# Perceiver layer: cross-attention, self-attention and a gated channel-mixing feed-forward

A Trainium2 kernel in raw Bass, and a series of changes to it. Each change is traced through the code, then its result is given.

The kernel handles 64 batches in eight groups of eight, and each engine walks its own fixed list of jobs. SP loads tokens, context and weights; PE forms the query-key products, scores, weighted sums and projections in PSUM banks; ACT, DVE and Pool copy, split, mask and normalise them. The score and weighing products run on upper and lower parts of their operands, where the lower part is what the subtraction of the upper leaves. Buffers such as `c_hl`, `pr` and `cx_in` rotate by `j % 2` or `j % NCTX`, and PSUM banks such as `post` and `pre` serve several kinds of job in turn. Semaphores counted per group, batch and step order every write and read across the engines.

## The inputs

The reference program's inputs, by name, type and shape:

~~~text
x: float32 [64, 32, 256]
ctx_768: float32 [64, 257, 192]
mask_1x1xSxS2_bk0: bool [1, 1, 32, 257]
L0_xattn_ln_gamma: float32 [256]
L0_xattn_ln_beta: float32 [256]
L0_xattn_Wq: float32 [256, 1024]
L0_xattn_Wkv: float32 [192, 2048]
L0_xattn_Wo: float32 [1024, 256]
L0_xattn_bo: float32 [256]
L0_attn_ln_gamma: float32 [256]
L0_attn_ln_beta: float32 [256]
L0_attn_W_qkv: float32 [256, 768]
L0_attn_b_qkv: float32 [768]
L0_attn_W_proj: float32 [256, 256]
L0_attn_b_proj: float32 [256]
L0_ffn_W_r: float32 [256, 256]
L0_ffn_W_k: float32 [256, 256]
L0_ffn_W_v: float32 [256, 256]
L0_ffn_mu_r: float32 [256]
L0_ffn_mu_k: float32 [256]
~~~

## The kernel

This version passes the check below. Parts that the changes do not touch are left out, as marked.

~~~python
from contextlib import ExitStack
import concourse.bass as bass
from concourse import mybir
ALU = mybir.AluOpType
ACT = mybir.ActivationFunctionType
AX = mybir.AxisListType
F32 = mybir.dt.float32
F32R = mybir.dt.float32r
I32 = mybir.dt.int32
U8 = mybir.dt.uint8
P = 128
NB, NQ, DM = 64, 32, 256
NK, DC = 257, 192
NKF = 256
NH, DH = 16, 64
SH, SD = 16, 16
GB = 8
NG = NB // GB
TOK = GB * NQ
XT_TILES = TOK // P
HT = 4
NT = NH // HT
NPAIR = NH // 2
NCTX = 4
EPS = 1e-5
BIG = 3.0e38
MASKED = 1.0e30
EXP_MAX = -87.0
RSQRT_SEED = float(0x5F3759DF)
NEWTON = 3
QK = [("main", 0), ("tail", 0), ("main", 1), ("main", 2), ("tail", 1), ("main", 3)]
N_QK = 2 * len(QK)
FIRST_USE = {0: 10, 3: 12}
PE_ORDER = (
# ... lines 35 to 38 left out
ACT_ORDER = (
# ... lines 40 to 44 left out
DVE_ORDER = (
# ... lines 46 to 50 left out
POOL_ORDER = (
    "XB CT:1 N0:0 CT:2 N1:0 L0:0 L1:0 N0:1 N1:1 X1 L0:1 CT:3 L1:1 N0:2 N1:2 CT:4 L0:2 L1:2 N0:3 W0 N1:3 W1 L0:3 N0:4 "
    "CT:5 L1:3 N1:4 L0:4 CT:6 L1:4 N0:5 CT:7 N1:5 N0:6 LX L0:5 L1:5 KA N1:6 L0:6 N0:7 L1:6 YO N1:7 L0:7 L1:7 CT:0").split()
PE_CLOSING = (
    "OT0 OT1 WO0 WO1 T2 KT QT SC0 VR SC1 PT0 PT1 PV T4 PJ T3 FR FK FV").split()
ACT_CLOSING = (
    "OT0 OT1 T2 KT QT E0 E1 PT0 PT1 PV T4 T3 M0 EZ FK").split()
DVE_CLOSING = (
    "WO0 WO1 B0 B1 B2 B3 B4 KM0 KM1 SC0 KM2 KM3 VR SC1 SM0 SM1 PJ C0 C1 C2 C3 C4 M1 FR SG FV").split()
POOL_CLOSING = (
    "XB X1 W0 W1 KA YO").split()
SETUP = "WK0 Q0 WK1 F0 Q1 WK2 F1 Q2 WK3 F2 Q3".split()
SETUP_TRANSPOSES = [name for name in SETUP if name[0] != "Q"]
POST_NAMES = ("OT0", "OT1", "WO0", "WO1", "T2", "QT", "KT", "VR", "SC0", "SC1", "PT0", "PT1", "PV", "T4",
              "PJ", "T3", "FR", "FK", "FV")
PRE = ("XT", "Q0", "Q1", "Q2", "Q3")
FOR_PRE = PRE + ("A0", "A1", "A2", "A3", "A4") + tuple(f"K{n}" for n in range(N_QK))
OF_BATCH = ("CU", "CL", "U0", "U1", "L0", "L1", "CT", "S0", "S1", "S2", "S3", "R0", "R1", "N0", "N1", "P0", "P1", "AC")
ONCE = ("LV0", "LV1")
OF_GROUP = ("LX", "LT")
AUX = [f"CT{name[3:]}" if name[:2] == "CT" else "LT" for name in PE_ORDER if name[:2] in ("CT", "LT")]
AUX = ["CT0"] + [name for name in AUX if name != "CT0"]
CLOSING_NEEDS = {"WO0": ("OT0", "OT1"), "QT": ("T2",), "KT": ("T2",), "VR": ("T2",), "SC0": ("QT",), "PV": ("PT0", "PT1", "VR"), "T4": ("PV",),
                 "PJ": ("T4",)}
DVE_POST = ("WO0", "WO1", "VR", "SC0", "SC1", "PJ", "FR", "FV")
LOWER_ON_DVE = ("CL",)
LN_LINKS = 5 + 3 * NEWTON
def perceiver_layer(nc, x, ctx_in, mask, g1, be1, Wq, Wkv, Wo, bo, g2, be2, Wqkv, bqkv, Wproj, bproj,
                    Wr, Wk, Wv, mur, muk, out):
    with ExitStack() as es:
        def sb(name, shape, dt=F32):
            return es.enter_context(nc.sbuf_tensor(name, shape, dt))
        def sem(name):
            return es.enter_context(nc.semaphore(name))
        def psum(name):
            return es.enter_context(nc.psum_tensor(name, [P, 512], F32))
# ... lines 87 to 126 left out
        UPPER, TAILS, LOWER = slice(0, P), slice(P, 2 * DC - P), slice(2 * DC - P, 2 * DC)
# ... lines 128 to 174 left out
        OT_BANKS = {"OT0": (post, pre), "OT1": (aux, ac_main)}
        CLOSING_BANKS = [ac_tail, probT, score[0], score[1], post, pre, aux, ac_main]
# ... lines 177 to 182 left out
        x_in, xres_in, stored = sem("x_in"), sem("xres_in"), sem("stored")
        ctx_loaded = [sem(f"ctx_loaded{r}") for r in range(NCTX)]
        lv_ready, col_ready = sem("lv_ready"), sem("col_ready")
        values_full, values_copied, lvc_in = sem("values_full"), sem("values_copied"), sem("lvc_in")
# ... lines 187 to 189 left out
        post_copied = {"ScalarE": sem("post_copied_act"), "VectorE": sem("post_copied_dve")}
        qk_full, qk_upper, qk_split, ctx_upper, kM_ready = (sem(n) for n in ("qk_full", "qk_upper", "qk_split", "ctx_upper", "kM_ready"))
        scores_done, scores_masked, exp_done = sem("scores_done"), sem("scores_masked"), sem("exp_done")
        recip_done, probs_ready, lastp_ready = sem("recip_done"), sem("probs_ready"), sem("lastp_ready")
        probT_full, probT_copied = sem("probT_full"), sem("probT_copied")
        prob_upper, prob_lower = sem("prob_upper"), sem("prob_lower")
        c_upper, c_lower, tail_lower = sem("c_upper"), sem("c_lower"), sem("tail_lower")
        ac_done, acm_copied, act_copied = sem("ac_done"), sem("acm_copied"), sem("act_copied")
        ln_link = [sem(f"ln_link{n}") for n in range(3)]
# ... lines 199 to 206 left out
        def token_rows(t, g):
            return t[bass.ds(g * TOK, TOK), :].rearrange("(a p) c -> p a c", p=P)
        def after(eng, s, value):
            if isinstance(value, int) and value <= 0:
                return
            eng.wait_ge(s, value)
        def alone(eng):
            eng.sem_inc(waits_passed)
        def nth(jobs, name, g):
            return g * len(jobs) + list(jobs).index(name) + 1
        def in_order(mine, g):
            order, closing = mine
            return [name for name in (closing if g == NG - 1 else order) if name in POST_NAMES]
        def post_count(mine, name, g):
            jobs = in_order(mine, g)
            return g * len(jobs) + jobs.index(name) + 1
        PE_POST = (PE_ORDER, PE_CLOSING)
        ACT_POST = tuple([name for name in order if name not in DVE_POST] for order in (ACT_ORDER, ACT_CLOSING))
        DVE_POST_JOBS = tuple([name for name in order if name in DVE_POST] for order in (DVE_ORDER, DVE_CLOSING))
        def issued(name, g):
            return post_count(PE_POST, name, g)
        def copied(name, g):
            if g < 0:
                return post_copied["ScalarE"], 0
            if name in DVE_POST:
                return post_copied["VectorE"], post_count(DVE_POST_JOBS, name, g)
            return post_copied["ScalarE"], post_count(ACT_POST, name, g)
        def post_bank(name, g):
            if g == NG - 1:
                return CLOSING_BANKS[closing_place(name) % len(CLOSING_BANKS)]
            return post
        def ot_banks(name, g):
            if g == NG - 1:
                return OT_BANKS[name]
            return post, pre
        def closing_place(name):
            return [n for n in in_order(PE_POST, NG - 1) if n not in OT_BANKS].index(name)
        def closing_before(name):
            n = closing_place(name) - len(CLOSING_BANKS)
            if n >= 0:
                return [x for x in in_order(PE_POST, NG - 1) if x not in OT_BANKS][n]
            return {-4: "OT0", -3: "OT0", -2: "OT1", -1: "OT1"}.get(n)
        def stream(order, closing):
            for g in range(NG):
                for job in order:
                    name, _, j = job.partition(":")
                    if name in OF_BATCH:
                        own = g + 1 if job == "CT:0" else g
                    elif name in ONCE:
                        own = g if g == 0 else NG
                    elif name in OF_GROUP:
                        own = g
                    else:
                        own = g + 1 if name in FOR_PRE else g - 1
                    if 0 <= own < NG:
                        yield name, own, int(j) if j else None
            for name in closing:
                yield name, NG - 1, None
        def context_lower(eng, g, j):
            eng.wait_ge(c_upper, g * GB + j + 1)
            c, src = c_hl[j % 2], cx_in[j % NCTX]
            eng.tensor_tensor(c[:, :, DC:2 * P], src[:, :, P:DC], c[:, :, P:DC], ALU.subtract)
            eng.tensor_tensor(c[:, :, LOWER], src[:, :, 0:P], c[:, :, UPPER], ALU.subtract).then_inc(c_lower, 1)
        def prob_lower_part(eng, g, j, half):
            n = 2 * (g * GB + j) + half + 1
            eng.wait_ge(prob_upper, n)
            cut = slice(half * 256, (half + 1) * 256)
            eng.tensor_tensor(prT_l[:, :, cut], prT[:, :, cut], prT_h[:, :, cut], ALU.subtract).then_inc(prob_lower, 1)
        def lower_parts(eng, name, g, j, mine):
            if not mine:
                return
            if name == "CL":
                context_lower(eng, g, j)
            else:
                prob_lower_part(eng, g, j, int(name[1]))
        es.enter_context(nc.allow_non_contiguous_dma(reason="per-channel vectors, one element to a partition"))
        block = es.enter_context(nc.Block())
        N_WEIGHTS, N_STAGED_FFN, N_SMALL, N_SETUP, N_ZEROED = 8, 3, 7, 8, 4
        @block.sync
        def _(sp):
            def load_ctx(b, slot):
                rows = ctx_in[bass.ds(b, 1), 0:NKF, :].rearrange("o (k p) c -> p (o k) c", p=P)
                sp.dma_start(cx_in[slot][:, :, 0:DC], rows).then_inc(ctx_loaded[slot], 16)
                sp.dma_start(cx_in[slot][:, :, DC:256], rows[:, :, P:DC]).then_inc(ctx_loaded[slot], 16)
            def column(v):
                return v.rearrange("(k p) -> p k", p=P)
            sp.dma_start(xn[:], token_rows(x_rows, 0)).then_inc(x_in, 16)
            sp.dma_start(wq[:], Wq.rearrange("(k p) n -> p k n", p=P)).then_inc(wq_in, 16)
            sp.dma_start(wk_main, Wkv[0:P, 0:NH * DH]).then_inc(wk_staged, 16)
            sp.dma_start(wk_tail, Wkv[P:DC, 0:NH * DH]).then_inc(wk_staged, 16)
            sp.dma_start(left_in[:, 0:DC], ctx_in[:, NKF, :]).then_inc(wk_staged, 16)
            sp.dma_start(left_in[:, DC:256], ctx_in[:, NKF, P:DC]).then_inc(wk_staged, 16)
            for n, v in ((G1, g1), (B1, be1), (G2, g2), (B2, be2), (MUR, mur), (MUK, muk)):
                sp.dma_start(cols[:, n, :], column(v)).then_inc(small_in, 16)
# ... lines 301 to 303 left out
            for r in range(4):
                sp.dma_start(mraw[r * NQ:(r + 1) * NQ, :], mask[0, 0, :, :]).then_inc(mask_in, 16)
            for r in range(NCTX):
                load_ctx(r, r)
            wv_all = Wkv[:, NH * DH:2 * NH * DH]
            sp.dma_start(wvn[:], wv_all[0:P, :]).then_inc(weights_in, 16)
            tails = wv_all[P:DC, :].rearrange("c (n r d) -> c n r d", r=2, d=P)
            for r in range(2):
                sp.dma_start(wvt[r * 64:r * 64 + 64], tails[:, :, r, :]).then_inc(weights_in, 16)
# ... lines 313 to 317 left out
            def store(g):
                sp.wait_ge(y_ready, g + 1)
                sp.dma_start(token_rows(out_rows, g), yo[:]).then_inc(stored, 16)
            def load_residual(g):
                after(sp, y_ready, g)
                sp.dma_start(xb[:], token_rows(x_rows, g)).then_inc(xres_in, 16)
            def spread_last_values():
                sp.wait_ge(values_copied, 2)
                for h in range(NH):
                    row = ((h % 4) * 4 + h // 4) * GB
                    sp.dma_start(lvc[row:row + GB], last_values[:, h * DH:(h + 1) * DH]).then_inc(lvc_in, 16)
            def group(g, has_pre, has_post):
# ... lines 330 to 332 left out
                if has_post:
                    load_residual(g - 1)
                else:
                    spread_last_values()
                for j in range(GB if has_pre else GB - NCTX):
                    sp.wait_ge(ac_done, g * GB + j + 1)
                    load_ctx(g * GB + j + NCTX, j % NCTX)
                if has_post:
                    store(g - 1)
# ... lines 342 to 347 left out
        def _(pool):
# ... lines 349 to 359 left out
            def columns(b, name):
                after(pool, scores_done, (b - 1) * NT)
                alone(pool)
                r = int(name[2]) % 2
                pool.tensor_copy(cT_h[r][:, :, NKF], left_h[:, :, bass.ds(b, 1)].rearrange("p k o -> p (k o)"))
                pool.tensor_copy(cT_l[r][:, :, NKF], left_l[:, :, bass.ds(b, 1)].rearrange("p k o -> p (k o)")).then_inc(col_ready, 1)
            def spread_values(g):
                if g == 0:
                    pool.wait_ge(lvc_in, 16 * NH)
                after(pool, post_full, issued("OT1", g - 1))
                alone(pool)
                own = keep[:].rearrange("p t e -> p (t e)").unsqueeze(2).broadcast_to([P, 8, DH])
                mine = lvc[:, bass.ds(g, 1), :].broadcast_to([P, 8, DH])
                pool.tensor_tensor(lv[:].rearrange("p t e d -> p (t e) d"), mine, own, ALU.mult).then_inc(lv_ready, 1)
            def normalise(g, j, half):
                pool.wait_ge(recip_done, 2 * (g * GB + j) + half + 1)
                alone(pool)
                for t in (2 * half, 2 * half + 1):
# ... lines 378 to 409 left out
            def run():
                for name, g, j in stream(POOL_ORDER, POOL_CLOSING):
                    if name == "CT":
                        columns(g * GB + j, f"CT{j}")
                    elif name in ("N0", "N1"):
                        normalise(g, j, int(name[1]))
                    elif name == "LX":
                        spread_values(g)
                    elif name in ("CL", "L0", "L1"):
                        lower_parts(pool, name, g, j, name not in LOWER_ON_DVE)
                    else:
                        job(name, g)
            pool.wait_ge(setup_copied, N_SETUP)
# ... lines 423 to 427 left out
        def _(pe):
            def transposes(bank, src):
                for a in range(2):
                    for k in range(2):
                        last = pe.transpose(bank[:, k * TOK + a * P:k * TOK + (a + 1) * P], src[:, a, k * P:(k + 1) * P], ident[:])
                return last
            def pre_job(name, g):
                after(pe, pre_free, nth(PRE, name, g) - 1)
                if name == "XT":
                    after(pe, qk_split, g * N_QK)
                    after(pe, *copied("OT1", g - 2))
                    pe.wait_ge(ln_ready[0], g + 1)
                    last = transposes(pre, xn)
                else:
                    n = int(name[1])
                    for i in range(2):
                        for k in range(2):
                            last = pe.matmul(pre[:, i * TOK:(i + 1) * TOK], wq[:, k, (2 * n + i) * P:(2 * n + i + 1) * P],
                                             xnT[:, k, :], start=(k == 0), stop=(k == 1))
                last.then_inc(pre_full, 1)
            def qk_job(n, g):
                if n % 2:
                    return
                d = n // 2
                banks = qk_banks[d % 2]
                if d == 0:
                    after(pe, scores_masked, g * GB * NT)
                    pe.wait_ge(pre_free, nth(PRE, "Q3", g))
                if d == 1:
                    after(pe, *copied("FV", g - 2))
                    if g == 1:
                        pe.wait_ge(values_copied, 2)
                if d >= 2:
                    pe.wait_ge(qk_split, g * N_QK + n - 2)
                kind, at = QK[d]
                if kind == "main":
                    for i in range(2):
                        for e in range(2):
                            for c in range(2):
                                rows, cut, pair = slice(e * 64, e * 64 + 64), slice(c * 64, c * 64 + 64), 2 * at + i
                                last = pe.matmul(banks[e][cut, i * TOK:(i + 1) * TOK], nwk[rows, pair, cut], qT[rows, pair, :],
                                                 start=True, stop=True)
                            if i == 1:
                                last.then_inc(qk_full, 1)
                else:
                    for u in range(2):
                        for e in range(2):
                            for c in range(2):
                                rows, pair = slice(e * 64, e * 64 + 64), 4 * at + 2 * u + c
                                last = pe.matmul(banks[e][c * 64:c * 64 + 64, u * TOK:(u + 1) * TOK], nwkt[rows, pair, :], qT[rows, pair, :],
                                                 start=True, stop=True)
                            if u == 1:
                                last.then_inc(qk_full, 1)
            def aux_job(name, g):
                after(pe, aux_free, nth(AUX, name, g) - 1)
                if name[:2] == "CT":
                    j = int(name[2])
                    pe.wait_ge(ctx_loaded[j % NCTX], g * 32 * (GB // NCTX) + 32 * (j // NCTX + 1))
                    for m in range(2):
                        for k in range(2):
                            last = pe.transpose(aux[:, k * NKF + m * P:k * NKF + (m + 1) * P],
                                                cx_in[j % NCTX][:, m, k * P:(k + 1) * P], ident[:])
                else:
                    pe.wait_ge(lastp_ready, (g + 1) * GB)
                    last = pe.transpose(aux[0:NT * GB, 0:P], lastp[:].rearrange("p t b -> p (t b)"), ident[:])
                last.then_inc(aux_full, 1)
            def last_row_values(n):
                if n == 0:
                    pe.wait_ge(qk_split, N_QK)
                else:
                    pe.wait_ge(values_copied, 1)
                for r in range(2):
                    own = post[0:NB, :].rearrange("b (t r x) -> b t r x", r=2, x=P)[:, :, r, :]
                    main = wvn[:, n * 512:(n + 1) * 512].rearrange("p (t r x) -> p t r x", r=2, x=P)[:, :, r, :]
                    pe.matmul(own, left[:, 0, :], main, start=(r == 0), stop=False, skip_group_check=True)
                    last = pe.matmul(own, left[:, 1 + r, :], wvt[:, 2 * n:2 * n + 2, :], start=False, stop=True, skip_group_check=True)
                last.then_inc(values_full, 1)
            def scores(g, j, t):
                n = j * NT + t
                if j == 0 and t in FIRST_USE:
                    pe.wait_ge(qk_split, g * N_QK + FIRST_USE[t])
                if n >= 2:
                    pe.wait_ge(scores_masked, g * GB * NT + n - 1)
                if t == 0:
                    pe.wait_ge(aux_free, nth(AUX, f"CT{j}", g))
                    pe.wait_ge(col_ready, g * GB + j + 1)
                tile = slice(t * P, (t + 1) * P)
                c_h, c_l = cT_h[j % 2], cT_l[j % 2]
                products = [(qk_h, c_h[:, 0]), (qk_h, c_l[:, 0]), (qk_l, c_h[:, 0]), (qk_t, c_h[:, 1]), (qk_t, c_l[:, 1])]
                for i, (q, c) in enumerate(products):
                    last = pe.matmul(score[t % 2][:, 0:NK + 1], q[:, j, tile], c, start=(i == 0), stop=(i == len(products) - 1))
                last.then_inc(scores_done, 1)
            def prob_transposes(g, j, half):
                n = 2 * (g * GB + j) + half
                pe.wait_ge(probs_ready, n + 1)
                after(pe, probT_copied, n)
                for m in range(2):
                    for i in range(2):
                        last = pe.transpose(probT[:, m * 256 + i * P:m * 256 + (i + 1) * P],
                                            pr[j % 2][:, 2 * half + i, m * P:(m + 1) * P], ident[:])
                last.then_inc(probT_full, 1)
            def weigh(g, j):
                n = 2 * (g * GB + j) + 2
                after(pe, acm_copied, g * GB + j)
                after(pe, act_copied, g * GB + j)
                pe.wait_ge(c_lower, g * GB + j + 1)
                pe.wait_ge(prob_upper, n)
                c = c_hl[j % 2]
                for m in range(2):
                    pe.matmul(ac_main[:], c[:, m, UPPER], prT_h[:, m, :], start=(m == 0), stop=False)
                    pe.matmul(ac_main[:], c[:, m, LOWER], prT_h[:, m, :], start=False, stop=False)
                    pe.matmul(ac_tail[:], c[:, m, TAILS], prT_h[:, m, :], start=(m == 0), stop=False)
                pe.wait_ge(prob_lower, n)
                for m in range(2):
                    pe.matmul(ac_main[:], c[:, m, UPPER], prT_l[:, m, :], start=False, stop=(m == 1))
                    last = pe.matmul(ac_tail[:], c[:, m, TAILS], prT_l[:, m, :], start=False, stop=(m == 1))
                last.then_inc(ac_done, 1)
            def post_job(name, g):
                if name not in POST_NAMES:
                    return
                bank = None if name in OT_BANKS else post_bank(name, g)
                order = in_order(PE_POST, g)
                n = order.index(name)
# ... lines 551 to 557 left out
                elif n > 0:
                    pe.wait_ge(*copied(order[n - 1], g))
                else:
                    after(pe, *copied(in_order(PE_POST, g - 1)[-1], g - 1))
                if name[:2] == "SC":
                    pe.wait_ge(kM_ready, 4 * g + 2 * int(name[2]) + 2)
                if name[:2] == "OT":
                    m = int(name[2])
                    banks = ot_banks(name, g)
                    if m == 0:
                        pe.wait_ge(acm_copied, (g + 1) * GB)
                        pe.wait_ge(act_copied, (g + 1) * GB)
                        pe.wait_ge(aux_free, (g + 1) * len(AUX))
                        pe.wait_ge(lv_ready, g + 1)
                        pe.wait_ge(values_copied, 2)
                        pe.wait_ge(qk_split, N_QK * (NG if g >= NG - 2 else g + 2))
                    quads = [(2 * m + i, slice(i * TOK, (i + 1) * TOK)) for i in range(2)]
                    for n, half in quads:
                        for r in range(2):
                            for e in range(2):
                                h = 4 * n + 2 * r + e
                                pe.matmul(banks[r][e * 64:e * 64 + 64, half], wvn[:, h * DH:(h + 1) * DH], acm[:, h, :],
                                          start=(n == 2 * m), stop=False, skip_group_check=True)
                    for n, half in quads:
                        for r in range(2):
                            rows = slice(r * 64, r * 64 + 64)
                            for e in range(2):
                                pe.matmul(banks[r][e * 64:e * 64 + 64, half], wvt[rows, n, e * DH:(e + 1) * DH], act_[rows, 2 * n + e, :],
                                          start=False, stop=False, skip_group_check=True)
                    for n, half in quads:
                        for r in range(2):
                            rows = slice(r * 64, r * 64 + 64)
                            for e in range(2):
                                last = pe.matmul(banks[r][e * 64:e * 64 + 64, half], lv[rows, n, e, :],
                                                 spread[rows].rearrange("p b q -> p (b q)"), start=False, stop=True, skip_group_check=True)
                elif name[:2] == "WO":
                    a = int(name[2])
                    for k in range(NPAIR):
                        last = pe.matmul(bank[:, 0:DM], qT[:, k, a * P:(a + 1) * P], wo[:, k, :],
                                         start=(k == 0), stop=(k == NPAIR - 1))
                elif name == "T2":
                    pe.wait_ge(ln_ready[1], g + 1)
                    last = transposes(bank, hn)
                elif name in ("QT", "KT"):
                    for c in range(2):
                        w0 = (0 if name == "QT" else DM) + c * P
                        for k in range(2):
                            last = pe.matmul(bank[:, c * TOK:(c + 1) * TOK], wqkv[:, k, w0:w0 + P], hT[:, k, :],
                                             start=(k == 0), stop=(k == 1))
                elif name[:2] == "SC":
                    a = int(name[2])
                    for c in range(2):
                        for b in range(4):
                            at = (a * 4 + b) * NQ
                            last = pe.matmul(bank[b * NQ:(b + 1) * NQ, c * 256:(c + 1) * 256], q2T[:, c, at:at + NQ],
                                             kM[:, c, :, b * NQ:(b + 1) * NQ], start=True, stop=True)
                elif name == "VR":
                    for k in range(2):
                        vw = wqkv[:, k, 2 * DM:3 * DM].rearrange("p (c r d) -> p c r d", c=4, r=4)
                        for b in range(GB):
                            for r in range(4):
                                last = pe.matmul(bank[r * NQ:(r + 1) * NQ, b * 64:(b + 1) * 64], hT[:, k, b * NQ:(b + 1) * NQ],
                                                 vw[:, :, r, :], start=(k == 0 and b == 0), stop=(k == 1), skip_group_check=True)
                elif name[:2] == "PT":
                    a = int(name[2])
# ... lines 623 to 626 left out
                elif name == "PV":
                    for a in range(2):
                        for c in range(4):
                            for b in range(4):
                                last = pe.matmul(bank[b * NQ:(b + 1) * NQ, a * DM + c * 64:a * DM + (c + 1) * 64],
                                                 p2T[:, a, c, b * NQ:(b + 1) * NQ],
                                                 vb[:, a * 4 + b, c].rearrange("p r d -> p (r d)"), start=True, stop=True)
                elif name == "T4":
                    last = transposes(bank, cv)
# ... lines 636 to 643 left out
                elif name == "FK":
                    pe.wait_ge(mixed, 2 * g + 2)
                    for m in range(2):
                        for k in range(2):
                            last = pe.matmul(bank[:, m * TOK:(m + 1) * TOK], wkT[:, k, m * P:(m + 1) * P], mix[:, 2 + k, :],
                                             start=(k == 0), stop=(k == 1))
                elif name == "FR":
# ... lines 651 to 718 left out
        def _(act):
            def pre_job(name, g):
                act.wait_ge(pre_full, nth(PRE, name, g))
                if name == "XT":
                    for k in range(2):
                        last = act.activation(xnT[:, k, :], pre[:, k * TOK:(k + 1) * TOK], ACT.Identity,
                                              bias=cols[:, B1, k:k + 1], scale=cols[:, G1, k:k + 1])
                else:
                    n = int(name[1])
                    last = act.activation(qT[:, 2 * n:2 * n + 2, :].rearrange("p n t -> p (n t)"), pre[:], ACT.Copy)
                last.then_inc(pre_free, 1)
            def qk_copy(n, g):
                act.wait_ge(qk_full, g * N_QK + n + 1)
                d, e = divmod(n, 2)
                kind, at = QK[d]
# ... lines 734 to 743 left out
            def context(b, name, g):
                act.wait_ge(aux_full, nth(AUX, name, g))
                after(act, scores_done, (b - 1) * NT)
                r = int(name[2]) % 2
                act.activation(cT_h[r][:, :, 0:NKF], aux[:].rearrange("p (k m) -> p k m", k=2), ACT.Copy).then_inc(ctx_upper, 1)
            def exponent(g, j, t):
                act.wait_ge(scores_masked, g * GB * NT + j * NT + t + 1)
                if t == 0:
                    after(act, probT_full, 2 * (g * GB + j - 1))
                    after(act, lastp_ready, g * GB + j - 1)
                act.activation(pr[j % 2][:, t, :], sm[:, t % 2, :], ACT.Exp, bias=nmx[:, j % 2, t:t + 1], scale=-1.0,
                               accum_out=ssum[:, j % 2, t:t + 1]).then_inc(exp_done, 1)
            def prob_copy(g, j, half):
                act.wait_ge(probT_full, 2 * (g * GB + j) + half + 1)
                after(act, prob_lower, 2 * (g * GB + j - 1) + half + 1)
                act.activation(prT[:, :, half * 256:(half + 1) * 256], probT[:].rearrange("p (m c) -> p m c", m=2),
                               ACT.Copy).then_inc(probT_copied, 1)
            def prob_upper_part(g, j, half):
                act.wait_ge(probT_copied, 2 * (g * GB + j) + half + 1)
                if half == 0:
                    after(act, ac_done, g * GB + j)
                cut = slice(half * 256, (half + 1) * 256)
                act.activation(prT_h[:, :, cut], prT[:, :, cut], ACT.Copy).then_inc(prob_upper, 1)
            def context_upper(g, j):
                act.wait_ge(aux_full, nth(AUX, f"CT{j}", g))
                after(act, ac_done, g * GB + j - 1)
                act.activation(c_hl[j % 2][:, :, 0:DC], cx_in[j % NCTX][:, :, 0:DC], ACT.Copy).then_inc(c_upper, 1)
            def weighed(g, j):
                act.wait_ge(ac_done, g * GB + j + 1)
                after(act, act_copied, g * GB + j)
                act.activation(act_low[:], ac_tail[64:128], ACT.Copy).then_inc(tail_lower, 1)
                act.activation(acm[:, :, j * NQ:(j + 1) * NQ], ac_main[:].rearrange("p (h q) -> p h q", q=NQ),
                               ACT.Copy).then_inc(acm_copied, 1)
# ... lines 777 to 872 left out
        def _(dve):
            def layer_norm(n, stage, g, src, dst, scale, shift):
                def linked(i):
                    dve.wait_ge(ln_link[n], g * LN_LINKS + i)
                w, y, q = lw[:, n, 0, :], lw[:, n, 1, :], lw[:, n, 2, :]
                if stage == 0:
                    dve.bn_stats(st[:, n, 0, :], src[:, 0, :])
                    dve.bn_stats(st[:, n, 1, :], src[:, 1, :]).then_inc(ln_link[n], 1)
                    linked(1)
                    alone(dve)
# ... lines 883 to 905 left out
            def norm_input(stage, g):
                if stage == 0:
                    dve.wait_ge(x_in, 16 * (g + 1))
                layer_norm(0, stage, g, xn, xn, 1.0 + EPS, EPS * EPS)
            def qk_lower(n, g):
                dve.wait_ge(qk_upper, g * N_QK + n + 1)
                d, e = divmod(n, 2)
                kind, at = QK[d]
                bank = qk_banks[d % 2][e]
                if kind == "main":
                    upper, dst = (t[:, :, 4 * at * NQ:(4 * at + 4) * NQ].rearrange("p b (i e q) -> p b i e q", e=2, q=NQ)[:, :, :, e] for t in (qk_h, qk_l))
                    dve.tensor_tensor(dst, bank[:].rearrange("p (i b q) -> p b i q", i=2, q=NQ), upper, ALU.subtract).then_inc(qk_split, 1)
                else:
                    heads = qk_t[:, :, 8 * at * NQ:(8 * at + 8) * NQ].rearrange("p b (u x q) -> p b u x q", u=2, q=NQ)
                    for c in range(2):
                        own, other = slice(c * 64, c * 64 + 64), slice(64 - c * 64, 128 - c * 64)
                        last = dve.tensor_tensor(heads[other, :, :, 2 * c + e], bank[own].rearrange("p (u b q) -> p b u q", u=2, q=NQ),
                                                 heads[own, :, :, 2 * c + e], ALU.subtract)
                    last.then_inc(qk_split, 1)
            def ctx_lower(b, name, g):
                dve.wait_ge(ctx_upper, b + 1)
                r = int(name[2]) % 2
                dve.tensor_tensor(cT_l[r][:, :, 0:NKF], aux[:].rearrange("p (k m) -> p k m", k=2),
                                  cT_h[r][:, :, 0:NKF], ALU.subtract).then_inc(aux_free, 1)
            def mask_scores(g, j, t):
                n = g * GB * NT + j * NT + t
                dve.wait_ge(scores_done, n + 1)
                after(dve, exp_done, n - 1)
                alone(dve)
                dve.tensor_tensor_reduce(sm[:, t % 2, :], score[t % 2][:, 0:NK], mbias[:], DH ** -0.5, BIG,
                                         ALU.add, ALU.min, nmx[:, j % 2, t:t + 1]).then_inc(scores_masked, 1)
            def reciprocals(g, j, half):
                dve.wait_ge(exp_done, g * GB * NT + j * NT + 2 * half + 2)
                s = slice(2 * half, 2 * half + 2)
                dve.reciprocal(rsum[:, j % 2, s], ssum[:, j % 2, s]).then_inc(recip_done, 1)
            def weighed(g, j):
                dve.wait_ge(tail_lower, g * GB + j + 1)
                upper, lower = (t.rearrange("p (n r e q) -> p n r e q", r=2, e=2, q=NQ) for t in (ac_tail[0:64], act_low[:]))
                for r in range(2):
                    own = act_[r * 64:r * 64 + 64, :, j * NQ:(j + 1) * NQ].rearrange("p (n e) q -> p n e q", e=2)
                    last = dve.tensor_tensor(own, upper[:, :, r], lower[:, :, r], ALU.add)
                last.then_inc(act_copied, 1)
            def aux_job(name, g):
                if name == "LT":
                    dve.wait_ge(aux_full, nth(AUX, name, g))
                    for r in range(4):
                        own = aux[0:NQ, r * NQ:(r + 1) * NQ].unsqueeze(1).broadcast_to([NQ, GB, NQ])
                        last = dve.tensor_tensor(spread[r * NQ:(r + 1) * NQ], own,
                                                 seqm[:].unsqueeze(2).broadcast_to([NQ, GB, NQ]), ALU.mult)
                    last.then_inc(aux_free, 1)
            def post_job(name, g):
# ... lines 957 to 975 left out
                elif name[:2] == "SC":
                    a = int(name[2])
                    dve.wait_ge(post_full, issued(name, g))
                    rows = bank[:].rearrange("p (h k) -> p h k", k=NQ)
                    dve.tensor_reduce(smx[:, a, :], rows, AX.X, ALU.max).then_inc(smx_ready, 1)
                    dve.wait_ge(smx_ready, 2 * g + a + 1)
                    dve.tensor_tensor(sc[:, a], rows, smx[:, a, :].unsqueeze(2).broadcast_to([P, SH, NQ]),
                                      ALU.subtract).then_inc(post_copied["VectorE"], 1)
                elif name[:2] == "SM":
                    a = int(name[2])
# ... lines 986 to 1054 left out
            dve.tensor_tensor(left_l[:].rearrange("p k b -> p (k b)"), wk_bank[0][:, 2 * DC:2 * DC + 2 * NB],
                              left_h[:].rearrange("p k b -> p (k b)"), ALU.subtract).then_inc(setup_copied, 1)
            for n in range(4):
                dve.wait_ge(setup_full, SETUP_TRANSPOSES.index(f"WK{n}") + 1)
                src = wk_bank[n][:, 0:2 * DC].rearrange("p (i c) -> p i c", i=2)
                dve.tensor_scalar(nwk[:, 2 * n:2 * n + 2, :], src[:, :, 0:P], -1.0, None, ALU.mult)
                dve.tensor_scalar(nwkt[:, 2 * n:2 * n + 2, :], src[:, :, P:DC], -1.0, None, ALU.mult).then_inc(setup_copied, 1)
            dve.wait_ge(ident_made, 2)
            dve.tensor_reduce(headm[:], ident[:].rearrange("p (h d) -> p h d", d=16), AX.X, ALU.add).then_inc(consts_made, 1)
# ... lines 1064 to 1082 left out
_INS = ["x", "ctx_768", "mask_1x1xSxS2_bk0", "L0_xattn_ln_gamma", "L0_xattn_ln_beta", "L0_xattn_Wq", "L0_xattn_Wkv",
        "L0_xattn_Wo", "L0_xattn_bo", "L0_attn_ln_gamma", "L0_attn_ln_beta", "L0_attn_W_qkv", "L0_attn_b_qkv",
        "L0_attn_W_proj", "L0_attn_b_proj", "L0_ffn_W_r", "L0_ffn_W_k", "L0_ffn_W_v", "L0_ffn_mu_r", "L0_ffn_mu_k"]
_OUTS = [((NB, NQ, DM), "float32")]
def kernel(**inputs):
# ... lines 1088 to 1093 left out
    for name in _INS:
        a = _np.ascontiguousarray(inputs[name])
        arrays[f"in_{name}_dram"] = a
        args.append(nc.dram_tensor(f"in_{name}_dram", a.shape, _mybir.dt.from_np(a.dtype), kind="ExternalInput").ap())
    for i, (shape, dtype) in enumerate(_OUTS):
        dt = _mybir.dt.from_np(_np.dtype(dtype))
        args.append(nc.dram_tensor(f"out_{i}_dram", shape, dt, kind="ExternalOutput").ap())
# ... lines 1101 to 1104 left out
~~~

## The check

Each version is built for the chip and then run in the instruction-level simulator with its race detector on. The run must end, and the outputs must be finite and agree with the reference within bounds. A version can fail by a data race (a PSUM bank conflict among them), a semaphore race, a deadlock, NaN or inf, wrong values, a read of memory that it has not written, or a refusal by the build. The simulator fills memory that was never written with NaN and refuses most reads of bytes that still belong to an earlier tile.

## Change 1, to the kernel above

~~~diff
--- before.py
+++ after.py
@@ -463,10 +463,8 @@
                 if kind == "main":
                     for i in range(2):
                         for e in range(2):
-                            for c in range(2):
-                                rows, cut, pair = slice(e * 64, e * 64 + 64), slice(c * 64, c * 64 + 64), 2 * at + i
-                                last = pe.matmul(banks[e][cut, i * TOK:(i + 1) * TOK], nwk[rows, pair, cut], qT[rows, pair, :],
-                                                 start=True, stop=True)
+                            rows, pair = slice(e * 64, e * 64 + 64), 2 * at + i
+                            last = pe.matmul(banks[e][:, i * TOK:(i + 1) * TOK], nwk[rows, pair, :], qT[rows, pair, :], start=True, stop=True)
                             if i == 1:
                                 last.then_inc(qk_full, 1)
                 else:
@@ -587,9 +585,8 @@
                     for n, half in quads:
                         for r in range(2):
                             rows = slice(r * 64, r * 64 + 64)
-                            for e in range(2):
-                                last = pe.matmul(banks[r][e * 64:e * 64 + 64, half], lv[rows, n, e, :],
-                                                 spread[rows].rearrange("p b q -> p (b q)"), start=False, stop=True, skip_group_check=True)
+                            last = pe.matmul(banks[r][:, half], lv[rows, n].rearrange("p e d -> p (e d)"),
+                                             spread[rows].rearrange("p b q -> p (b q)"), start=False, stop=True, skip_group_check=True)
                 elif name[:2] == "WO":
                     a = int(name[2])
                     for k in range(NPAIR):
~~~

The change replaces two 64-column matmuls by one 128-column matmul in the main branch of `qk_job` and in the `lv`-by-`spread` step of the `OT` jobs. Two things are to be checked: whether `nwk[rows, pair, :]` puts each column on the partition of `banks[e]` that `cut` gave it, and whether `banks[r][:, half]` accumulates onto bits set across all 128 partitions.

`nwk[:, 2 * n:2 * n + 2, :]` is filled from `src[:, :, 0:P]`, so its last index has 128 columns. A matmul sends stationary column x to output partition x. With `cut`, columns 0 to 63 went to partitions 0 to 63 and columns 64 to 127 to 64 to 127; `nwk[rows, pair, :]` sends each to the same partition, over the same 64 rows and the same `qT[rows, pair, :]`. The `start=True` at i = 1 clears bits, not data (the Trainium skill, "PSUM — Partial Sum Buffer"), so columns 0 to 255 survive. `qk_full` still rises once for each e, at i == 1.

In the `OT` jobs, the `wvn` matmuls with n == 2 * m carry `start` on partitions 0 to 63 and 64 to 127 of each bank, clearing all four quadrants and setting columns 0 to 255. The next n finds columns 256 to 511 clear, overwrites them and sets their bits. The `wvt` matmuls then add. Every bit under `banks[r][:, half]` is set, so the wide matmul with `start=False` adds on all 128 partitions.

Verdict: it passes the check.

Result: the version passed the check.

## Change 2, on top of change 1

~~~diff
--- before.py
+++ after.py
@@ -264,9 +264,7 @@
                 yield name, NG - 1, None
         def context_lower(eng, g, j):
             eng.wait_ge(c_upper, g * GB + j + 1)
-            c, src = c_hl[j % 2], cx_in[j % NCTX]
-            eng.tensor_tensor(c[:, :, DC:2 * P], src[:, :, P:DC], c[:, :, P:DC], ALU.subtract)
-            eng.tensor_tensor(c[:, :, LOWER], src[:, :, 0:P], c[:, :, UPPER], ALU.subtract).then_inc(c_lower, 1)
+            eng.tensor_tensor(c_hl[j % 2][:, 1], cx_in[j % NCTX][:, :, 0:DC], c_hl[j % 2][:, 0], ALU.subtract).then_inc(c_lower, 1)
         def prob_lower_part(eng, g, j, half):
             n = 2 * (g * GB + j) + half + 1
             eng.wait_ge(prob_upper, n)
@@ -585,8 +583,9 @@
                     for n, half in quads:
                         for r in range(2):
                             rows = slice(r * 64, r * 64 + 64)
-                            last = pe.matmul(banks[r][:, half], lv[rows, n].rearrange("p e d -> p (e d)"),
-                                             spread[rows].rearrange("p b q -> p (b q)"), start=False, stop=True, skip_group_check=True)
+                            for e in range(2):
+                                last = pe.matmul(banks[r][e * 64:e * 64 + 64, half], lv[rows, n, e, :],
+                                                 spread[rows].rearrange("p b q -> p (b q)"), start=False, stop=True, skip_group_check=True)
                 elif name[:2] == "WO":
                     a = int(name[2])
                     for k in range(NPAIR):
~~~

The change makes `context_lower` one subtraction from `c_hl[j % 2][:, 0]` into `c_hl[j % 2][:, 1]`, and splits the `lv`-by-`spread` matmul into two 64-column halves. Two things are to be checked: whether those indices select the upper and lower parts in the shape of `cx_in[j % NCTX][:, :, 0:DC]`, and whether `weigh` finds `UPPER`, `TAILS` and `LOWER` correctly filled for both `m`.

ACT's `context_upper` writes `c_hl[j % 2][:, :, 0:DC]`, columns 0 to 191 for both key blocks, and raises `c_upper`. `LOWER` is `slice(2 * DC - P, 2 * DC)`, columns 256 to 383, so a block's row reaches column 383. The middle index is the block m of `c[:, m, UPPER]`. `c_hl[j % 2][:, 0]` is therefore the whole row of block 0, not the upper parts of both blocks.

The first call has j = 0 and passes at a `c_upper` of 1. Its subtraction reads columns 0 to 383 of block 0 in `c_hl[0]`, of which ACT has written 0 to 191. Columns 192 to 383 were filled by the two removed lines, so half of the operand is unwritten when DVE reads it. A chip would subtract whatever bytes lay there.

`weigh` holds a second fault. The result lands on block 1's row, over its `UPPER` columns 0 to 127, and `c[:, 0, LOWER]` gets nothing. But `weigh` waits for `c_lower`, which this same subtraction raises, so DVE's read comes first.

Verdict: it reads memory that it has not written, or goes out of bounds.

Result: the version read memory that it had not written, or went out of bounds.

~~~text
RuntimeError: Attempt to read data for sbuf tensor c_hl0 (id: 50) accessed memory that's partially uninitialized
~~~

## Change 3, to the kernel above

~~~diff
--- before.py
+++ after.py
@@ -587,9 +587,8 @@
                     for n, half in quads:
                         for r in range(2):
                             rows = slice(r * 64, r * 64 + 64)
-                            for e in range(2):
-                                last = pe.matmul(banks[r][e * 64:e * 64 + 64, half], lv[rows, n, e, :],
-                                                 spread[rows].rearrange("p b q -> p (b q)"), start=False, stop=True, skip_group_check=True)
+                            last = pe.matmul(banks[r][:, half], lv[rows, n].rearrange("p e d -> p (e d)"),
+                                             spread[rows].rearrange("p b q -> p (b q)"), start=False, stop=True, skip_group_check=True)
                 elif name[:2] == "WO":
                     a = int(name[2])
                     for k in range(NPAIR):
~~~

The change issues the `lv`-by-`spread` product of the `OT` jobs as one 128-column matmul over both values of `e`. Two things are to be checked: whether the flattened `lv[rows, n]` sends head `e` to partitions `e * 64` to `e * 64 + 63` of `banks[r]`, and whether the earlier `wvn` and `wvt` matmuls leave `banks[r][:, half]` ready to accumulate on all 128 partitions.

`spread_values` views `lv` by "p t e d -> p (t e) d" as 8 rows of `DH` = 64, so `lv[rows, n]` holds two values of e with 64 columns each. Flattened by "p e d -> p (e d)", head e takes columns e * 64 to e * 64 + 63, and a stationary column lands on the output partition of its number. These are the partitions that `banks[r][e * 64:e * 64 + 64, half]` named. Both heads used the same 64 rows of `spread`, 8 * 32 = 256 columns wide, so one moving operand serves both.

For n == 2 * m, the `wvn` loop runs e = 0 and e = 1 with `start` set, which clears the bits of the bank in quadrants 0-1 and then 2-3 and sets columns 0 to 255. The second n, without `start`, overwrites columns 256 to 511 and sets those. The `wvt` matmuls add to both halves. The wide matmul has `start=False` and meets set bits in all four quadrants, so it adds everywhere. `lv_ready` and `aux_free` were awaited at m == 0, so its operands are complete.

Verdict: it passes the check.

Result: the version passed the check.
